# A change to a kernel

A Trainium2 kernel in raw Bass. Each change is traced through the code before it is run; then its result is given, and at the end why.

## The inputs

From the reference program:

~~~python
kernel_name = 'mk_hybrid_d1_jaxref_r8_a1f707'
~~~

The reference program's inputs, by name, type and shape:

~~~text
L0_attn_a_x: float32 [8, 512, 128]
L0_attn_a_Wq: float32 [128, 128]
L0_attn_a_Wk: float32 [128, 128]
L0_attn_a_Wv: float32 [128, 128]
L0_attn_a_g_scale: float32 []
L0_attn_b_Wq: float32 [128, 1024]
L0_attn_b_Wk: float32 [128, 1024]
L0_attn_b_Wv: float32 [128, 1024]
L0_attn_b_Wo: float32 [1024, 128]
L0_attn_b_rel_bias_table: float32 [32, 16]
L0_ffn_w_router: float32 [128, 8]
L0_ffn_w1: float32 [8, 128, 512]
L0_ffn_b1: float32 [8, 512]
L0_ffn_w2: float32 [8, 512, 128]
L0_ffn_b2: float32 [8, 128]
~~~

## The kernel

This version passes the check below. Parts that the changes do not touch are left out, as marked.

~~~python
import math
from contextlib import ExitStack
import numpy as np
# ... lines 4 to 9 stand in the diff
ACT = mybir.ActivationFunctionType
AX = mybir.AxisListType
P = 128
B, S, D = 8, 512, 128
TB = S // P
NT = B * TB
N_TOK = B * S
HEADS = 16
DA = D // HEADS
VW = 32
DH = 64
PAIRS = HEADS // 2
GROUPS = HEADS // 4
HID = 512
HC = HID // P
E_N, TOPK = 8, 2
CAP = int(1.5 * 4 * 256 * TOPK / E_N)
CT = CAP // P
N_SLOT = E_N * CAP
ROW = D + 2
LN_EPS = 1e-5
L2_EPS = 1e-12
NEWTON = 3
BUCKETS = 32
REL = 1024
WREL = S + (TB - 1) * P
# ... lines 36 to 46 stand in the diff
def wait(eng, signal, b, k):
    eng.wait_ge(signal.sem, signal.at(b, k))
class Chain:
    def __init__(self, eng, sem):
        self.eng, self.sem, self.n = eng, sem, 0
    def step(self, ins):
        self.n += 1
        ins.then_inc(self.sem, 1)
    def hold(self):
        self.eng.wait_ge(self.sem, self.n)
    def link(self, ins):
        self.step(ins)
        self.hold()
class NormSignals:
    def __init__(self, sem, tag):
        self.step = Signal(sem(f"ln_step_{tag}"), 2 * TB)
        self.var = Signal(sem(f"ln_var_{tag}"), 1)
        self.rstd = Signal(sem(f"ln_rstd_{tag}"), 1)
        self.ready = Signal(sem(f"xn_ready_{tag}"), TB)
# ... lines 66 to 68 left out
def norm_vector(nc, dve, g, sig, buf, b, out_of, free_out):
# ... lines 70 to 73 left out
    dve.sem_inc(g["passed"], 1)
# ... lines 75 to 80 left out
    for i in range(TB):
        nc.vector.tensor_scalar(out_of(i), x_res[:, b * TB + i, :], buf["moments"][:, i, 0:1],
                                buf["rstd"][:, i:i + 1], ALU.subtract, ALU.mult).then_inc(sig.ready.sem, 1)
def norm_pool(nc, pool, g, sig, buf, b):
    wait(pool, sig.var, b, 1)
    nc.gpsimd.tensor_tensor(buf["rstd"][:, :], buf["var"][:, :], g["neg_half"][:, 0:TB],
                            ALU.pow).then_inc(sig.rstd.sem, 1)
def setup(nc, g, sem):
    ident, ident_low, upper = g["ident"], g["ones"], g["upper"]
# ... lines 90 to 92 left out
    with ExitStack() as mem:
# ... lines 94 to 96 left out
        table = mem.enter_context(nc.sbuf_tensor("bias_table", [BUCKETS, HEADS], F32))
        rows = mem.enter_context(nc.sbuf_tensor("bias_rows", [HEADS, REL], F32))
        rows_ps = mem.enter_context(nc.psum_tensor("bias_rows_ps", [HEADS, REL], F32))
        block = mem.enter_context(nc.Block())
        @block.sync
        def _(sp):
# ... lines 103 to 106 left out
            for q in range(4):
                sp.dma_start(g["bias_skew"].rearrange("h p r -> h p r")[:, q * 32:q * 32 + 32, :],
                             rows[:, :].unsqueeze(1).to_broadcast([HEADS, 32, REL])).then_inc(table_out, 16)
# ... lines 110 to 112 left out
        def _(act):
# ... lines 114 to 123 left out
            for q in range(2):
                nc.scalar.activation(rows[:, q * 512:q * 512 + 512], rows_ps[:, q * 512:q * 512 + 512],
                                     ACT.Copy).then_inc(table_sb, 1)
            act.wait_ge(cleared, 16 * 10)
        @block.tensor
        def _(pe):
            pe.wait_ge(table_in, 32)
            for q in range(2):
                last = nc.tensor.matmul(rows_ps[:, q * 512:q * 512 + 512], table[:, :],
                                        onehot[:, q * 512:q * 512 + 512], start=True, stop=True)
            last.then_inc(table_ps, 1)
        @block.gpsimd
        def _(pool):
# ... lines 137 to 140 left out
            nc.gpsimd.iota(blank[:, :, ROW - 1:ROW].bitcast(I32), pattern=[[0, N_SLOT // P], [0, 1]],
                           base=N_TOK * TOPK, channel_multiplier=0).then_inc(zero_ready, 1)
            ch.step(nc.gpsimd.memset(ident[:, :], 0.0))
            ch.step(nc.gpsimd.memset(g["ones"][:, :], 1.0))
            ch.link(nc.gpsimd.memset(upper[:, :], 1.0))
            ch.step(nc.gpsimd.affine_select(out=ident[:, :], in_=ident[:, :], compare_op=ALU.not_equal,
                                            fill=1.0, base=0, pattern=[[-1, P]], channel_multiplier=1))
            ch.link(nc.gpsimd.affine_select(out=upper[:, :], in_=upper[:, :], compare_op=ALU.is_gt,
                                            fill=0.0, base=0, pattern=[[1, P]], channel_multiplier=-1))
            nc.gpsimd.memset(g["scratch"][:, :], 0.0).then_inc(g["consts_ready"], 1)
def attention_a(nc, g, sem):
    ctx = ExitStack()
    with ctx:
        def sb(name, shape, dt=F32):
            return ctx.enter_context(nc.sbuf_tensor(name, shape, dt))
        def ps(name, cols):
            return ctx.enter_context(nc.psum_tensor(name, [P, cols], F32))
        ln = NormSignals(sem, "a")
        lnb = norm_buffers(sb, "a")
        x_res = g["x_res"]
        xn = sb("xn_a", [P, TB, D])
        xT = sb("xT_a", [D, S])
# ... lines 163 to 165 left out
        norms = sb("norms", [P, TB * 2 * HEADS])
        norms_c = sb("norms_c", [P, TB * 2 * HEADS])
        inv_norms = sb("inv_norms", [P, TB * 2 * HEADS])
        newton = sb("newton", [P, TB * 2 * HEADS])
        newton2 = sb("newton2", [P, TB * 2 * HEADS])
# ... lines 171 to 173 left out
        q_stack = sb("q_stack", [P, HEADS, S], BF16)
        k_stack = sb("k_stack", [P, HEADS, S], BF16)
        v_stage = sb("v_stage", [P, TB, HEADS, DA])
        v_ext = sb("v_ext", [P, TB, HEADS, VW])
        probs = [sb(f"probs_a{n}", [P, 4, 2 * S]) for n in range(2)]
# ... lines 179 to 184 left out
        score_ps = [ps(f"score_ps{n}", 2 * S) for n in range(2)]
        aux_ps = ps("aux_ps", 2 * S)
        o_ps = ps("o_ps", S)
        t_ps = ps("t_ps", S)
# ... lines 189 to 192 left out
        xT_ready = Signal(sem("xT_ready_a"), 1)
        qk_ps = Signal(sem("qk_ps"), 1)
        v_ps = Signal(sem("v_ps"), 1)
        sq_ready = Signal(sem("sq_ready"), 1)
        v_staged = Signal(sem("v_staged"), 1)
        v_ready = Signal(sem("v_ready"), GROUPS)
# ... lines 199 to 202 left out
        rest_ready = Signal(sem("rest_ready"), 1)
# ... lines 204 to 207 left out
        NCH = 32
        AT_PE = [3, 7, 11, 17]
        AT_ACT = [5, 9, 13, 20, 23]
        s_ready = Signal(sem("s_ready"), NCH)
        p_ready = Signal(sem("p_ready"), NCH)
        av_done = Signal(sem("av_done"), 8)
# ... lines 214 to 216 left out
        res_done = Signal(sem("res_done_a"), 4)
# ... lines 218 to 220 left out
        def _(sp):
# ... lines 222 to 224 left out
            sp.dma_start(gs[:, :], g["g_scale"].to_broadcast([P, 1])).then_inc(gs_in, 16)
            sp.wait_ge(clear_a, 3)
            def parts_to_dram(b):
# ... lines 228 to 233 left out
                sp.sem_inc(g["passed_sp"], 1)
# ... lines 235 to 244 left out
            with sp.Fori(0, B - 1) as b:
                for grp in range(GROUPS):
                    wait(sp, stacks_in[grp], b, 16 * 6)
                    sp.sem_inc(g["passed_sp"], 1)
                parts_to_dram(b + 1)
                for grp in range(GROUPS):
                    wait(sp, s_ready, b, 8 * grp + 8)
                    stacks(grp)
        @block.gpsimd
        def _(pool):
# ... lines 255 to 261 left out
            def move_v(grp):
                heads = slice(4 * grp, 4 * grp + 4)
                nc.gpsimd.tensor_copy(v_ext[:, :, heads, 0:DA], v_stage[:, :, heads, :]).then_inc(v_ready.sem, 1)
# ... lines 265 to 268 left out
            with pool.Fori(0, B - 1) as b:
                norm_pool(nc, pool, g, ln, lnb, b + 1)
                wait(pool, v_staged, b + 1, 1)
                for grp in range(GROUPS):
                    wait(pool, av_done, b, 2 * grp + 2)
                    pool.sem_inc(g["passed_pool"], 1)
                    move_v(grp)
        @block.scalar
        def _(act):
# ... lines 278 to 302 left out
            def attend(b, more):
                for c in range(NCH):
# ... lines 305 to 311 left out
                    nc.scalar.activation(probs[q % 2][:, c % 4, :], score_ps[c % 2][:, :], ACT.Exp,
                                         bias=gbound[:, :], scale=gs[:, :]).then_inc(p_ready.sem, 1)
# ... lines 314 to 389 left out
        def _(pe):
            pe.wait_ge(w_in, 48)
            for n in range(3):
                last = nc.tensor.transpose(t_ps[:, n * P:(n + 1) * P], w_raw[:, n, :], g["ident"][:, :])
            last.then_inc(w_ps, 1)
            pe.wait_ge(w_ready, 1)
            def prepare(b, stage):
                if stage == 0:
                    wait(pe, ln.ready, b, TB)
                    wait(pe, lo_ready, 0, b)
                    for i in range(TB):
                        last = nc.tensor.transpose(aux_ps[:, i * P:(i + 1) * P], xn[:, i, :], g["ident"][:, :])
                    last.then_inc(xT_ps.sem, 1)
                elif stage == 1:
                    wait(pe, xT_ready, b, 1)
                    for i in range(TB):
                        last = nc.tensor.matmul(aux_ps[:, S + i * D:S + (i + 1) * D], xT[:, i * P:(i + 1) * P],
                                                w3[:, 2 * D:3 * D], start=True, stop=True)
                    last.then_inc(v_ps.sem, 1)
                elif stage == 2:
                    wait(pe, v_staged, b, 1)
                    for i in range(TB):
                        last = nc.tensor.matmul(aux_ps[:, i * 2 * D:(i + 1) * 2 * D], xT[:, i * P:(i + 1) * P],
                                                w3[:, 0:2 * D], start=True, stop=True)
                    last.then_inc(qk_ps.sem, 1)
                else:
                    wait(pe, unit_ready, b, 1)
                    for n in range(2):
                        for i in range(TB):
                            last = nc.tensor.transpose(aux_ps[:, n * S + i * P:n * S + (i + 1) * P],
                                                       qk_unit[:, i, n * D:(n + 1) * D], g["ident"][:, :])
                    last.then_inc(qkT_ps.sem, 1)
            def scores(b, c):
                q, hh = c // 4, c % 4
                grp, half = q // 2, q % 2
                head = grp * 4 + hh
                if c % 8 == 0:
                    wait(pe, stacks_in[grp], b, 16 * 6)
                if c >= 2:
                    wait(pe, p_ready, b, c - 1)
                for n in range(2):
                    kt = half * 2 + n
                    last = nc.tensor.matmul(score_ps[c % 2][:, n * S:(n + 1) * S],
                                            k_stack[:, head, kt * P:(kt + 1) * P], q_stack[:, head, :],
                                            start=True, stop=True)
                last.then_inc(s_ready.sem, 1)
            def values(b, q, part):
                grp, half, n = q // 2, q % 2, part // 2
                if part == 0:
                    wait(pe, p_ready, b, 4 * q + 4)
                    if half == 0:
                        wait(pe, v_ready, b, grp + 1)
                        if grp >= 1:
                            wait(pe, o_copied, b, grp)
                for hh in (2 * (part % 2), 2 * (part % 2) + 1):
                    last = nc.tensor.matmul(o_ps[hh * VW:(hh + 1) * VW, :],
                                            v_ext[:, half * 2 + n, grp * 4 + hh, :],
                                            probs[q % 2][:, hh, n * S:(n + 1) * S],
                                            start=(half == 0 and n == 0), stop=(half == 1 and n == 1),
                                            skip_group_check=True)
                if part == 3:
                    last.then_inc(av_done.sem, 1)
            def to_tokens(b, grp):
# ... lines 453 to 457 left out
                for i in range(TB):
                    last = nc.tensor.transpose(t_ps[:, i * P:(i + 1) * P], o_sb[:, i * P:(i + 1) * P],
# ... lines 460 to 478 left out
def route(nc, g, sem, f):
    ctx = ExitStack()
    with ctx:
        def sb(name, shape, dt=F32):
            return ctx.enter_context(nc.sbuf_tensor(f"{name}_r{f}", shape, dt))
        def ps(name, cols):
            return ctx.enter_context(nc.psum_tensor(f"{name}_r{f}", [P, cols], F32))
        ln = NormSignals(sem, f"r{f}")
        lnb = norm_buffers(sb, "n")
        rows = [sb(f"rows{k}", [P, NT, ROW]) for k in range(TOPK)]
        xn = sb("xn", [P, TB, D])
        xT = sb("xT", [D, S])
# ... lines 491 to 497 left out
        before = [wide("before0"), wide("before1")]
        rev = sb("rev", [P, E_N])
        base = sb("base", [P, E_N])
# ... lines 501 to 503 left out
        top, m1, m2, wm, tot, rtot, pos, addr, over = [slim(n) for n in
# ... lines 505 to 511 left out
        xT_ps, xT_ready = Signal(sem(f"xT_ps_r{f}"), 1), Signal(sem(f"xT_ready_r{f}"), 1)
# ... lines 513 to 525 left out
        def _(act):
            with act.Fori(0, B) as b:
                wait(act, xT_ps, b, 1)
                nc.scalar.activation(xT[:, :], T_ps[:, :], ACT.Copy).then_inc(xT_ready.sem, 1)
                for k in range(TOPK):
                    nc.scalar.activation(rows[k][:, bass.ds(b * TB, TB), 0:D], xn[:, :, :],
                                         ACT.Copy).then_inc(rows_ready.sem, 1)
                wait(act, l_ps, b, 1)
                nc.scalar.activation(logits[:, bass.ds(b * TB, TB), :],
                                     L_ps[:, :].rearrange("p (t e) -> p t e", e=E_N),
                                     ACT.Copy).then_inc(l_ready.sem, 1)
            act.wait_ge(sh_ready, 1)
            nc.scalar.activation(ex[:, :, :], shifted[:, :, :], ACT.Exp).then_inc(ex_ready, 1)
        @block.tensor
        def _(pe):
            pe.wait_ge(w_in, 16)
            with pe.Fori(0, B) as b:
                wait(pe, ln.ready, b, TB)
                wait(pe, xT_ready, 0, b)
                for i in range(TB):
                    last = nc.tensor.transpose(T_ps[:, i * P:(i + 1) * P], xn[:, i, :], g["ident"][:, :])
                last.then_inc(xT_ps.sem, 1)
                wait(pe, xT_ready, b, 1)
                wait(pe, l_ready, 0, b)
                for i in range(TB):
                    last = nc.tensor.matmul(L_ps[:, i * E_N:(i + 1) * E_N], xT[:, i * P:(i + 1) * P],
                                            w_router[:, :], start=True, stop=True)
                last.then_inc(l_ps.sem, 1)
# ... lines 554 to 559 left out
        def _(dve):
# ... lines 561 to 571 left out
            wait(dve, l_ready, 0, B)
            ch.link(V.tensor_reduce(top[:, :], logits[:, :, :], AX.X, ALU.max))
            V.tensor_tensor(shifted[:, :, :], logits[:, :, :], over_e(top), ALU.subtract).then_inc(sh_ready, 1)
# ... lines 575 to 613 left out
        def _(pool):
# ... lines 615 to 618 left out
            nc.gpsimd.iota(pair_no[:, :, :], pattern=[[P * TOPK, NT], [1, TOPK]], base=0,
                           channel_multiplier=TOPK).then_inc(iotas, 1)
            with pool.Fori(0, B) as b:
                norm_pool(nc, pool, g, ln, lnb, b)
# ... lines 623 to 629 left out
def experts(nc, g, sem, f):
    ctx = ExitStack()
    with ctx:
        def sb(name, shape, dt=F32):
            return ctx.enter_context(nc.sbuf_tensor(f"{name}_f{f}", shape, dt))
        def ps(name, cols):
            return ctx.enter_context(nc.psum_tensor(f"{name}_f{f}", [P, cols], F32))
        two = range(2)
        rows = [sb(f"rows{n}", [P, CT, ROW]) for n in two]
        w1 = [sb(f"w1{n}", [D, HID]) for n in two]
        w2 = [sb(f"w2{n}", [P, HC, D]) for n in two]
        b1 = [sb(f"b1{n}", [P, HC]) for n in two]
        b2 = [sb(f"b2{n}", [P, D]) for n in two]
        rT = sb("rT", [D, CAP])
        hT = sb("hT", [P, HC, CAP])
        o_b = [sb(f"o_b{n}", [P, CT, D]) for n in two]
        o_g = [sb(f"o_g{n}", [P, CT, D]) for n in two]
        T_ps = ps("T", S)
        H_ps = [ps(f"H{n}", S) for n in range(4)]
        O_ps = [ps(f"O{n}", S) for n in two]
        loaded = [Signal(sem(f"e_loaded{f}{n}"), 16 * 5) for n in two]
        o_ps = [Signal(sem(f"o_ps{f}{n}"), 1) for n in two]
        ob_ready = [Signal(sem(f"ob_ready{f}{n}"), 1) for n in two]
        og_ready = [Signal(sem(f"og_ready{f}{n}"), 1) for n in two]
        sent = [sem(f"e_sent{f}{n}") for n in two]
        freed = [Signal(sem(f"e_freed{f}{n}"), 1) for n in two]
# ... lines 656 to 659 left out
        def _(sp):
            prime(sp)
            with sp.Fori(0, E_N // 2) as pair:
                for n in two:
# ... lines 664 to 668 left out
                    sp.dma_start(b1[n][:, :], g["b1"].rearrange("e (c p) -> e p c", p=P)[e], allow_slow_non_contiguous=True).then_inc(loaded[n].sem, 16)
                    sp.dma_start(b2[n][:, :], g["b2"][e].unsqueeze(0).to_broadcast([P, D])).then_inc(loaded[n].sem, 16)
        @block.tensor
        def _(pe):
            with pe.Fori(0, E_N // 2) as pair:
                for n in two:
# ... lines 675 to 677 left out
                    for c in range(CT):
                        last = nc.tensor.transpose(T_ps[:, c * P:(c + 1) * P], rows[n][:, c, 0:D], g["ident"][:, :])
                    last.then_inc(rT_ps.sem, 1)
# ... lines 681 to 687 left out
                    for c in range(CT):
                        for m in range(HC):
                            last = nc.tensor.matmul(O_ps[n][:, c * D:(c + 1) * D], hT[:, m, c * P:(c + 1) * P],
                                                    w2[n][:, m, :], start=(m == 0), stop=(m == HC - 1))
                    last.then_inc(o_ps[n].sem, 1)
        @block.scalar
        def _(act):
            with act.Fori(0, E_N // 2) as pair:
                for n in two:
                    e = pair * 2 + n
                    wait(act, rT_ps, e, 1)
                    nc.scalar.activation(rT[:, :], T_ps[:, 0:CAP], ACT.Copy).then_inc(rT_ready.sem, 1)
                    wait(act, o_ps[1 - n], 0, pair + n)
                    for m in range(HC):
                        wait(act, h_ps, e, m + 1)
                        nc.scalar.activation(hT[:, m, :], H_ps[m][:, 0:CAP], ACT.Relu,
                                             bias=b1[n][:, m:m + 1]).then_inc(h_ready.sem, 1)
        @block.vector
        def _(dve):
            with dve.Fori(0, E_N // 2) as pair:
                for n in two:
                    wait(dve, freed[n], 0, pair)
                    wait(dve, o_ps[n], pair, 1)
                    wait(dve, og_ready[n], 0, pair)
                    nc.vector.tensor_tensor(o_b[n][:, :, :], O_ps[n][:, 0:CT * D].rearrange("p (c d) -> p c d", d=D),
                                            b2[n][:, :].unsqueeze(1).to_broadcast([P, CT, D]), ALU.add).then_inc(ob_ready[n].sem, 1)
                    wait(dve, ob_ready[n], pair, 1)
                    nc.vector.tensor_tensor(o_g[n][:, :, :], o_b[n][:, :, :],
                                            rows[n][:, :, D:D + 1].to_broadcast([P, CT, D]), ALU.mult).then_inc(og_ready[n].sem, 1)
        @block.gpsimd
        def _(pool):
            for e in range(E_N):
# ... lines 720 to 726 left out
                if e >= 1:
                    pool.wait_ge(sent[1 - n], 16 * CT * ((e + 1) // 2))
                    pool.sem_inc(freed[1 - n].sem, 1)
            pool.wait_ge(sent[1], 16 * CT * (E_N // 2))
def combine(nc, g, sem, f, last):
    with ExitStack() as ctx:
# ... lines 733 to 735 left out
        y_d = g["y_pairs"][f].rearrange("(b t p k) d -> b p t k d", b=B, t=TB, k=TOPK)
        @block.sync
        def _(sp):
            for b in range(B):
# ... lines 740 to 744 left out
        def _(dve):
            for b in range(B):
                dve.wait_ge(y_in, 16 * (b + 1))
                x_b = g["x_res"][:, b * TB:(b + 1) * TB, :]
                for k in range(TOPK):
                    nc.vector.tensor_tensor(x_b, x_b, y[b % 2][:, :, k, :], ALU.add).then_inc(added, 1)
                    dve.wait_ge(added, TOPK * b + k + 1)
        @block.scalar
        def _(act):
            if last:
                for b in range(B):
                    act.wait_ge(added, TOPK * (b + 1))
                    act.dma_start(g["out"].rearrange("b (t p) d -> b p t d", p=P)[b],
                                  g["x_res"][:, b * TB:(b + 1) * TB, :]).then_inc(x_out, 16)
                act.wait_ge(x_out, 16 * B)
def attention_b(nc, g, sem):
    ctx = ExitStack()
    with ctx:
        def sb(name, shape, dt=F32):
# ... lines 764 to 769 stand in the diff
        xn = sb("xn_b", [P, TB, D])
        xT = sb("xT_b", [D, S])
        wq = sb("wq", [D, HEADS * DH])
        wk = sb("wk", [D, HEADS * DH])
        wv = sb("wv", [D, HEADS * DH])
# ... lines 775 to 812 stand in the diff
            for dst, name in ((wq, "b_Wq"), (wk, "b_Wk"), (wv, "b_Wv")):
                sp.dma_start(dst[:, :], g[name]).then_inc(w_in, 16)
            sp.dma_start(wo[:, :, :], g["b_Wo"].rearrange("(n p) d -> p n d", p=P)).then_inc(w_in, 16)
            flat = g["bias_skew"].rearrange("h p r -> h (p r)")
# ... lines 817 to 1007 stand in the diff
        def sem(name):
            return ctx.enter_context(nc.semaphore(name))
        def sb(name, shape, dt=F32):
            return ctx.enter_context(nc.sbuf_tensor(name, shape, dt))
        g["x_res"] = sb("x_res", [P, NT, D])
        g["ident"] = sb("ident", [P, P])
        g["ones"] = sb("ones_sq", [P, P])
        g["upper"] = sb("upper", [P, P])
        g["neg_half"] = sb("neg_half", [P, 8])
        g["scratch"] = sb("const_flag", [P, 1])
        g["consts_ready"] = sem("consts_ready")
        g["passed"] = sem("passed")
        g["passed_sp"] = sem("passed_sp")
        g["passed_pool"] = sem("passed_pool")
        g["bias_skew"] = nc.dram_tensor("bias_skew", (HEADS, P, REL), F32, kind="Internal").ap()
        g["q_parts"] = nc.dram_tensor("q_parts", (5, DA, HEADS, S), BF16, kind="Internal").ap()
        g["k_parts"] = nc.dram_tensor("k_parts", (3, DA, HEADS, S), BF16, kind="Internal").ap()
        g["inv_rows"] = nc.dram_tensor("inv_rows", (PAIRS, 2, TB, P), F32, kind="Internal").ap()
# ... lines 1026 to 1036 left out
def bucket_onehot():
# ... lines 1038 to 1040 left out
    far = np.log(np.maximum(dist, 1).astype(np.float32) / np.float32(exact)) / np.float32(math.log(128 / exact)) * np.float32(n - exact)
# ... lines 1042 to 1048 left out
def kernel(**inputs):
# ... lines 1050 to 1062 left out
    g["out"] = nc.dram_tensor("out_0", (B, S, D), F32, kind="ExternalOutput").ap()
# ... lines 1064 to 1066 left out
~~~

## The check

Each version is built for the chip and then run in the instruction-level simulator with its race detector on. The run must end, and the outputs must be finite and agree with the reference within bounds. A version can fail by a data race, a semaphore race, a deadlock, NaN or inf, wrong values, a read of memory that it has not written, or a refusal by the build. The simulator fills memory that was never written with NaN and refuses most reads of bytes that still belong to an earlier tile.

## Change 1, to the kernel above

~~~diff
--- before.py
+++ after.py
@@ -4,6 +4,7 @@
 import concourse.bass as bass
 from concourse import mybir
 F32 = mybir.dt.float32
+F32R = mybir.dt.float32r
 BF16 = mybir.dt.bfloat16
 I32 = mybir.dt.int32
 ALU = mybir.AluOpType
@@ -36,11 +37,12 @@
 class Signal:
     BASE = 1
     made = []
-    def __init__(self, sem, per):
-        self.sem, self.per = sem, per
-        Signal.made.append(self)
+    def __init__(self, sem, per, primed=True):
+        self.sem, self.per, self.base = sem, per, self.BASE if primed else 0
+        if primed:
+            Signal.made.append(self)
     def at(self, b, k):
-        return self.BASE + b * self.per + k
+        return self.base + b * self.per + k
 def prime(eng):
     while Signal.made:
         eng.sem_inc(Signal.made.pop().sem, Signal.BASE)
@@ -764,6 +766,7 @@
             return ctx.enter_context(nc.sbuf_tensor(name, shape, dt))
         def ps(name, cols):
             return ctx.enter_context(nc.psum_tensor(name, [P, cols], F32))
+        two = range(2)
         ln = NormSignals(sem, "b")
         lnb = norm_buffers(sb, "b")
         x_res = g["x_res"]
@@ -775,38 +778,45 @@
         wo = sb("wo", [P, PAIRS, D])
         bias = sb("bias", [P, HEADS, WREL])
         v = sb("v_b", [P, TB, HEADS * DH])
-        q_one = [[sb(f"q_one{n}{s}", [P, S]) for s in range(2)] for n in range(2)]
-        kT = [sb(f"kT{n}", [P, S]) for n in range(2)]
-        biased = [sb(f"biased{n}", [P, S]) for n in range(2)]
-        top = [sb(f"top{n}", [P, TB]) for n in range(2)]
-        neg_top = [sb(f"neg_top{n}", [P, TB]) for n in range(2)]
-        probs = [sb(f"probs_b{n}", [P, TB, S]) for n in range(2)]
-        sums = [sb(f"sums{n}", [P, 2, TB]) for n in range(2)]
-        inv = [sb(f"inv{n}", [P, 2, TB]) for n in range(2)]
-        inv_row = [sb(f"inv_row{n}", [P, S]) for n in range(2)]
-        pT = [sb(f"pT{n}", [P, TB, S]) for n in range(2)]
+        q_both = [[sb(f"q_both{n}{s}", [P, S], F32R) for s in two] for n in two]
+        k_high = [[sb(f"k_high{n}{s}", [P, S], F32R) for s in two] for n in two]
+        k_rest = [[sb(f"k_rest{n}{s}", [P, S], F32R) for s in two] for n in two]
+        q_rest = [sb(f"q_rest{n}", [P, S], F32R) for n in two]
+        biased = [sb(f"biased{n}", [P, S]) for n in two]
+        top = [sb(f"top{n}", [P, TB]) for n in two]
+        neg_top = [sb(f"neg_top{n}", [P, TB]) for n in two]
+        probs = [sb(f"probs_b{n}", [P, TB, S]) for n in two]
+        sums = [sb(f"sums{n}", [P, 2, TB]) for n in two]
+        inv = [sb(f"inv{n}", [P, 2, TB]) for n in two]
+        inv_row = [sb(f"inv_row{n}", [P, S]) for n in two]
+        pT = [sb(f"pT{n}", [P, TB, S]) for n in two]
         ctxT = sb("ctxT", [P, PAIRS, S])
-        s_ps = [ps(f"s_ps{n}", S) for n in range(2)]
-        p_ps = [ps(f"p_ps{n}", S) for n in range(2)]
+        s_ps = [ps(f"s_ps{n}", S) for n in two]
+        p_ps = [ps(f"p_ps{n}", S) for n in two]
         o_ps = ps("o_psb", S)
-        q_ps = [ps(f"q_ps{n}", S) for n in range(2)]
+        q_ps = [ps(f"q_ps{n}", S) for n in two]
         y_ps = ps("y_ps", S)
         w_in, bias_in = sem("wb_in"), sem("bias_in")
-        clear_b = sem("clear_b")
         xT_ps, xT_ready = Signal(sem("xT_ps_b"), 1), Signal(sem("xT_ready_b"), 1)
         v_ps, v_ready = Signal(sem("v_ps_b"), 2 * TB), Signal(sem("v_ready_b"), 2 * TB)
         qk_ps = Signal(sem("qk_ps_b"), 2 * PAIRS)
-        q_ready, k_ready = Signal(sem("q_ready_b"), 2 * PAIRS), Signal(sem("k_ready_b"), PAIRS)
+        high_ready = Signal(sem("high_ready"), 4 * PAIRS)
+        rest_ready = Signal(sem("rest_ready_b"), 3 * PAIRS)
+        halves_in = [Signal(sem(f"halves_in{n}"), 16 * 6 * PAIRS // 2) for n in two]
         NQ = HEADS * TB
         s_ready, biased_ready = Signal(sem("s_ready_b"), NQ), Signal(sem("biased_ready"), NQ)
         neg_ready = Signal(sem("neg_ready"), NQ)
         p_ready = Signal(sem("p_ready_b"), NQ)
         pT_ps, pT_ready = Signal(sem("pT_ps"), NQ), Signal(sem("pT_ready"), NQ)
         av_done = Signal(sem("av_done_b"), PAIRS)
-        inv_ready, inv_out, inv_in = Signal(sem("inv_ready"), PAIRS), Signal(sem("inv_out"), 16 * PAIRS), Signal(sem("inv_in"), 32 * PAIRS)
+        inv_ready = Signal(sem("inv_ready"), PAIRS)
+        inv_out = Signal(sem("inv_out"), 16 * PAIRS, primed=False)
+        inv_in = Signal(sem("inv_in"), 32 * PAIRS, primed=False)
         ctx_ready = Signal(sem("ctx_ready"), PAIRS)
         y_done, res_done = Signal(sem("y_done_b"), 1), Signal(sem("res_done_b"), 1)
         block = ctx.enter_context(nc.Block())
+        def other(s):
+            return slice((1 - s) * DH, (2 - s) * DH)
         @block.sync
         def _(sp):
             prime(sp)
@@ -817,191 +827,299 @@
             for h in range(HEADS):
                 row = flat[h, P - 1:P - 1 + P * (REL - 1)].rearrange("(p r) -> p r", r=REL - 1)[:, 0:WREL]
                 sp.dma_start(bias[:, h, :], row).then_inc(bias_in, 16)
-            with sp.Fori(0, B) as b:
-                for n in range(PAIRS):
-                    wait(sp, inv_ready, b, n + 1)
-                    row = g["inv_rows"][n]
-                    sp.dma_start(row.rearrange("s t p -> p s t"), inv[n % 2][:, :, :], allow_slow_non_contiguous=True).then_inc(inv_out.sem, 16)
-                    wait(sp, inv_out, b, 16 * (n + 1))
-                    sp.sem_inc(g["passed_sp"], 1)
-                    if n >= 2:
-                        wait(sp, ctx_ready, b, n - 1)
-                    else:
-                        wait(sp, ctx_ready, 0, b * PAIRS)
-                    for s in range(2):
-                        sp.dma_start(inv_row[n % 2][s * DH:(s + 1) * DH, :],
-                                     row[s].rearrange("t p -> (t p)").unsqueeze(0).to_broadcast([DH, S])).then_inc(inv_in.sem, 16)
-                    wait(sp, inv_in, b, 32 * (n + 1))
-                    sp.sem_inc(g["passed_sp"], 1)
+            def halves(b, n):
+                m = n % 2
+                wait(sp, rest_ready, b, 3 * n + 1)
+                sp.sem_inc(g["passed_sp"], 1)
+                for s in two:
+                    own = other(1 - s)
+                    sp.dma_start(q_both[m][s][other(s), :].bitcast(F32), q_rest[m][own, :].bitcast(F32)).then_inc(halves_in[m].sem, 16)
+                wait(sp, rest_ready, b, 3 * n + 3)
+                sp.sem_inc(g["passed_sp"], 1)
+                for s in two:
+                    own = other(1 - s)
+                    for t in (k_high, k_rest):
+                        sp.dma_start(t[m][s][other(s), :].bitcast(F32), t[m][s][own, :].bitcast(F32)).then_inc(halves_in[m].sem, 16)
+            halves(0, 0)
+            with sp.Fori(0, B - 1) as b:
+                for n in range(1, PAIRS):
+                    halves(b, n)
+                halves(b + 1, 0)
+            for n in range(1, PAIRS):
+                halves(B - 1, n)
         @block.gpsimd
         def _(pool):
-            for n in range(2):
-                nc.gpsimd.memset(q_one[n][0][DH:P, :], 0.0).then_inc(clear_b, 1)
-                pool.wait_ge(clear_b, 2 * n + 1)
-                nc.gpsimd.memset(q_one[n][1][0:DH, :], 0.0).then_inc(clear_b, 1)
-                pool.wait_ge(clear_b, 2 * n + 2)
-            with pool.Fori(0, B) as b:
-                norm_pool(nc, pool, g, ln, lnb, b)
+            def inverse_rows(b, n):
+                wait(pool, inv_ready, b, n + 1)
+                pool.sem_inc(g["passed_pool"], 1)
+                row = g["inv_rows"][n]
+                pool.dma_start(row.rearrange("s t p -> p s t"), inv[n % 2][:, :, :], allow_slow_non_contiguous=True).then_inc(inv_out.sem, 16)
+                wait(pool, inv_out, b, 16 * (n + 1))
+                pool.sem_inc(g["passed_pool"], 1)
+                if n >= 2:
+                    wait(pool, ctx_ready, b, n - 1)
+                else:
+                    wait(pool, ctx_ready, 0, b * PAIRS)
+                pool.sem_inc(g["passed_pool"], 1)
+                for s in two:
+                    pool.dma_start(inv_row[n % 2][s * DH:(s + 1) * DH, :],
+                                   row[s].rearrange("t p -> (t p)").unsqueeze(0).to_broadcast([DH, S])).then_inc(inv_in.sem, 16)
+            norm_pool(nc, pool, g, ln, lnb, 0)
+            with pool.Fori(0, B - 1) as b:
+                for n in range(PAIRS):
+                    inverse_rows(b, n)
+                    if n == 0:
+                        norm_pool(nc, pool, g, ln, lnb, b + 1)
+            for n in range(PAIRS):
+                inverse_rows(B - 1, n)
         @block.tensor
         def _(pe):
             pe.wait_ge(w_in, 64)
-            pe.wait_ge(clear_b, 4)
-            with pe.Fori(0, B) as b:
+            def rows_T(b, done):
                 wait(pe, ln.ready, b, TB)
-                wait(pe, res_done, 0, b)
+                wait(pe, res_done, 0, done)
                 for i in range(TB):
                     last = nc.tensor.transpose(y_ps[:, i * P:(i + 1) * P], xn[:, i, :], g["ident"][:, :])
                 last.then_inc(xT_ps.sem, 1)
-                wait(pe, xT_ready, b, 1)
-                for m in range(2 * TB):
-                    i, half = m // 2, m % 2
-                    if m >= 2:
-                        wait(pe, v_ready, b, m - 1)
-                    nc.tensor.matmul(q_ps[m % 2][:, :], xT[:, i * P:(i + 1) * P], wv[:, half * S:(half + 1) * S],
-                                     start=True, stop=True).then_inc(v_ps.sem, 1)
-                def project(n):
-                    if n == 0:
-                        wait(pe, v_ready, b, 2 * TB)
+            def make_v(b, m, first=False):
+                if m == 0 and not first:
+                    wait(pe, rest_ready, b - 1, 3 * PAIRS - 2)
+                elif m == 1 and not first:
+                    wait(pe, rest_ready, b - 1, 3 * PAIRS)
+                elif m == TB and not first:
+                    wait(pe, rest_ready, b, 1)
+                elif m == TB + 1 and not first:
+                    wait(pe, rest_ready, b, 3)
+                elif m >= 2:
+                    wait(pe, v_ready, b, m - 1)
+                i, half = m % TB, m // TB
+                nc.tensor.matmul(q_ps[m % 2][:, :], xT[:, i * P:(i + 1) * P], wv[:, half * S:(half + 1) * S],
+                                 start=True, stop=True).then_inc(v_ps.sem, 1)
+            def project(b, n, first=False):
+                for part, w in enumerate((wq, wk)):
+                    if n == 0 and not first:
+                        wait(pe, v_ready, b, TB - 1 + part)
+                    elif n <= 1:
+                        wait(pe, v_ready, b, 2 * TB - 1 + part)
+                        if n == 1:
+                            wait(pe, rest_ready, b, 1 + 2 * part)
                     else:
-                        wait(pe, q_ready, b, 2 * n)
-                    nc.tensor.matmul(q_ps[0][:, :], wq[:, n * P:(n + 1) * P], xT[:, :], start=True, stop=True).then_inc(qk_ps.sem, 1)
-                    if n > 0:
-                        wait(pe, k_ready, b, n)
-                    nc.tensor.matmul(q_ps[1][:, :], wk[:, n * P:(n + 1) * P], xT[:, :], start=True, stop=True).then_inc(qk_ps.sem, 1)
-                def scores(h, i):
-                    n, s, c = h // 2, h % 2, h * TB + i
-                    if i == 0:
-                        wait(pe, q_ready, b, 2 * n + 2)
-                        wait(pe, k_ready, b, n + 1)
-                    if c >= 2:
-                        wait(pe, biased_ready, b, c - 1)
-                    nc.tensor.matmul(s_ps[c % 2][:, :], q_one[n % 2][s][:, i * P:(i + 1) * P], kT[n % 2][:, :],
-                                     start=True, stop=True).then_inc(s_ready.sem, 1)
-                def turn(h, kt):
-                    c = h * TB + kt
+                        wait(pe, rest_ready, b, 3 * (n - 1) + 1 + 2 * part)
+                    nc.tensor.matmul(q_ps[part][:, :], w[:, n * P:(n + 1) * P], xT[:, :],
+                                     start=True, stop=True).then_inc(qk_ps.sem, 1)
+            def scores(b, h, i):
+                n, s, c = h // 2, h % 2, h * TB + i
+                if i == 0 and s == 0:
+                    wait(pe, high_ready, b, 4 * n + 4)
+                    wait(pe, halves_in[n % 2], b, 16 * 6 * (n // 2 + 1))
+                if c >= 2:
+                    wait(pe, biased_ready, b, c - 1)
+                else:
+                    wait(pe, biased_ready, 0, b * NQ)
+                q_i = q_both[n % 2][s][:, i * P:(i + 1) * P]
+                nc.tensor.matmul(s_ps[c % 2][:, :], q_i, k_high[n % 2][s][:, :], start=True, stop=False)
+                nc.tensor.matmul(s_ps[c % 2][:, :], q_i, k_rest[n % 2][s][:, :], start=False, stop=True).then_inc(s_ready.sem, 1)
+            def turn(b, h, kt):
+                c = h * TB + kt
+                if kt == 0:
                     wait(pe, p_ready, b, (h + 1) * TB)
-                    if c >= 2:
-                        wait(pe, pT_ready, b, c - 1)
-                    for i in range(TB):
-                        last = nc.tensor.transpose(p_ps[c % 2][:, i * P:(i + 1) * P],
-                                                   probs[h % 2][:, i, kt * P:(kt + 1) * P], g["ident"][:, :])
-                    last.then_inc(pT_ps.sem, 1)
-                def values(n):
-                    wait(pe, pT_ready, b, (2 * n + 2) * TB)
-                    if n >= 1:
-                        wait(pe, ctx_ready, b, n)
-                    for kt in range(TB):
-                        for s in range(2):
-                            h = 2 * n + s
-                            last = nc.tensor.matmul(o_ps[s * DH:(s + 1) * DH, :], v[:, kt, h * DH:(h + 1) * DH],
-                                                    pT[s][:, kt, :], start=(kt == 0), stop=(kt == TB - 1),
-                                                    skip_group_check=True)
-                    last.then_inc(av_done.sem, 1)
-                project(0)
+                if c >= 2:
+                    wait(pe, pT_ready, b, c - 1)
+                else:
+                    wait(pe, pT_ready, 0, b * NQ)
+                for i in range(TB):
+                    last = nc.tensor.transpose(p_ps[c % 2][:, i * P:(i + 1) * P],
+                                               probs[h % 2][:, i, kt * P:(kt + 1) * P], g["ident"][:, :])
+                last.then_inc(pT_ps.sem, 1)
+            def values(b, n):
+                wait(pe, pT_ready, b, (2 * n + 2) * TB)
+                if n >= 1:
+                    wait(pe, ctx_ready, b, n)
+                for kt in range(TB):
+                    for s in two:
+                        h = 2 * n + s
+                        last = nc.tensor.matmul(o_ps[s * DH:(s + 1) * DH, :], v[:, kt, h * DH:(h + 1) * DH],
+                                                pT[s][:, kt, :], start=(kt == 0), stop=(kt == TB - 1),
+                                                skip_group_check=True)
+                last.then_inc(av_done.sem, 1)
+            def batch(b, more):
                 for h in range(HEADS + 1):
-                    if h < HEADS and h % 2 == 0 and h > 0:
-                        pass
                     for i in range(TB):
                         if h < HEADS:
-                            scores(h, i)
+                            scores(b, h, i)
+                        if i == 0 and h % 2 == 1 and h >= 3:
+                            values(b, (h - 3) // 2)
                         if h >= 1:
-                            turn(h - 1, i)
-                    if h % 2 == 1 and h < HEADS - 1:
-                        project((h + 1) // 2)
-                    if h % 2 == 0 and h >= 2:
-                        values(h // 2 - 1)
+                            turn(b, h - 1, i)
+                        if i == 1 and h % 2 == 0:
+                            if h // 2 + 1 < PAIRS:
+                                project(b, h // 2 + 1)
+                            elif h == HEADS - 2 and more:
+                                project(b + 1, 0)
+                        if i == 3 and h == 12 and more:
+                            rows_T(b + 1, b)
+                        if h == 13 and more:
+                            if i == 0:
+                                wait(pe, xT_ready, b + 1, 1)
+                            make_v(b + 1, i)
+                values(b, PAIRS - 1)
+                if more:
+                    for m in range(TB, 2 * TB):
+                        make_v(b + 1, m)
                 wait(pe, ctx_ready, b, PAIRS)
                 for i in range(TB):
                     for n in range(PAIRS):
                         last = nc.tensor.matmul(y_ps[:, i * D:(i + 1) * D], ctxT[:, n, i * P:(i + 1) * P], wo[:, n, :],
                                                 start=(n == 0), stop=(n == PAIRS - 1))
                 last.then_inc(y_done.sem, 1)
+            rows_T(0, 0)
+            wait(pe, xT_ready, 0, 1)
+            for m in range(2 * TB):
+                make_v(0, m, first=True)
+            project(0, 0, first=True)
+            with pe.Fori(0, B - 1) as b:
+                batch(b, True)
+            batch(B - 1, False)
         @block.scalar
         def _(act):
-            act.wait_ge(clear_b, 4)
-            with act.Fori(0, B) as b:
+            def copy_xT(b):
                 wait(act, xT_ps, b, 1)
                 nc.scalar.activation(xT[:, :], y_ps[:, :], ACT.Copy).then_inc(xT_ready.sem, 1)
-                for m in range(2 * TB):
-                    i, half = m // 2, m % 2
-                    wait(act, v_ps, b, m + 1)
-                    nc.scalar.activation(v[:, i, half * S:(half + 1) * S], q_ps[m % 2][:, :], ACT.Copy).then_inc(v_ready.sem, 1)
-                def queries(n):
-                    wait(act, qk_ps, b, 2 * n + 1)
-                    if n >= 2:
-                        wait(act, s_ready, b, 2 * (n - 1) * TB)
-                    for s in range(2):
-                        r = slice(s * DH, (s + 1) * DH)
-                        nc.scalar.activation(q_one[n % 2][s][r, :], q_ps[0][r, :], ACT.Copy,
-                                             scale=1.0 / math.sqrt(DH)).then_inc(q_ready.sem, 1)
-                queries(0)
+            def copy_v(b, m):
+                wait(act, v_ps, b, m + 1)
+                i, half = m % TB, m // TB
+                nc.scalar.activation(v[:, i, half * S:(half + 1) * S], q_ps[m % 2][:, :], ACT.Copy).then_inc(v_ready.sem, 1)
+            def high(b, n, before):
+                wait(act, s_ready, *before)
+                wait(act, qk_ps, b, 2 * n + 1)
+                for s in two:
+                    nc.scalar.activation(q_both[n % 2][s][:, :], q_ps[0][:, :], ACT.Copy,
+                                         scale=1.0 / math.sqrt(DH)).then_inc(high_ready.sem, 1)
+                wait(act, qk_ps, b, 2 * n + 2)
+                for s in two:
+                    nc.scalar.activation(k_high[n % 2][s][:, :], q_ps[1][:, :], ACT.Copy).then_inc(high_ready.sem, 1)
+            def exps(b, h, i):
+                c = h * TB + i
+                wait(act, neg_ready, b, c + 1)
+                if i == 0:
+                    if h >= 2:
+                        wait(act, pT_ps, b, (h - 1) * TB)
+                    if h % 2 == 0:
+                        if h >= 4:
+                            wait(act, inv_ready, b, h // 2 - 1)
+                        else:
+                            wait(act, inv_ready, 0, b * PAIRS)
+                nc.scalar.activation(probs[h % 2][:, i, :], biased[c % 2][:, :], ACT.Exp,
+                                     bias=neg_top[h % 2][:, i:i + 1],
+                                     accum_out=sums[(h // 2) % 2][:, h % 2, i:i + 1]).then_inc(p_ready.sem, 1)
+            def copy_pT(b, h, kt):
+                c = h * TB + kt
+                wait(act, pT_ps, b, c + 1)
+                if kt == 0:
+                    if h >= 2:
+                        wait(act, av_done, b, h // 2)
+                    else:
+                        wait(act, av_done, 0, b * PAIRS)
+                nc.scalar.activation(pT[h % 2][:, kt, :], p_ps[c % 2][:, :], ACT.Copy).then_inc(pT_ready.sem, 1)
+            def batch(b, more):
                 for h in range(HEADS + 1):
                     for i in range(TB):
                         if h < HEADS:
-                            c = h * TB + i
-                            wait(act, neg_ready, b, c + 1)
+                            exps(b, h, i)
+                        if h >= 1:
+                            copy_pT(b, h - 1, i)
+                        if i == 2 and h % 2 == 0:
+                            n = h // 2 + 1
+                            if n < PAIRS:
+                                high(b, n, (b, (2 * n - 2) * TB) if n >= 2 else (0, b * NQ))
+                            elif h == HEADS - 2 and more:
+                                high(b + 1, 0, (b, 14 * TB))
+                        if h == 13 and more:
                             if i == 0:
-                                if h >= 2:
-                                    wait(act, pT_ps, b, (h - 1) * TB)
-                            if i == 0 and h % 2 == 0 and h >= 4:
-                                wait(act, inv_ready, b, h // 2 - 1)
-                            nc.scalar.activation(probs[h % 2][:, i, :], biased[c % 2][:, :], ACT.Exp,
-                                                 bias=neg_top[h % 2][:, i:i + 1],
-                                                 accum_out=sums[(h // 2) % 2][:, h % 2, i:i + 1]).then_inc(p_ready.sem, 1)
-                        if h >= 1:
-                            c = (h - 1) * TB + i
-                            wait(act, pT_ps, b, c + 1)
-                            if h >= 3:
-                                wait(act, av_done, b, (h - 1) // 2)
-                            nc.scalar.activation(pT[(h - 1) % 2][:, i, :], p_ps[c % 2][:, :], ACT.Copy).then_inc(pT_ready.sem, 1)
-                    if h % 2 == 1 and h < HEADS - 1:
-                        queries((h + 1) // 2)
+                                copy_xT(b + 1)
+                                wait(act, av_done, b, PAIRS // 2)
+                            else:
+                                copy_v(b + 1, i - 1)
+                            if i == 3:
+                                copy_v(b + 1, 3)
+                if more:
+                    wait(act, av_done, b, PAIRS)
+                    for m in range(TB, 2 * TB):
+                        copy_v(b + 1, m)
+            copy_xT(0)
+            for m in range(2 * TB):
+                copy_v(0, m)
+            high(0, 0, (0, 0))
+            with act.Fori(0, B - 1) as b:
+                batch(b, True)
+            batch(B - 1, False)
         @block.vector
         def _(dve):
             dve.wait_ge(bias_in, 16 * HEADS)
-            with dve.Fori(0, B) as b:
+            def norm(b):
                 norm_vector(nc, dve, g, ln, lnb, b, lambda i: xn[:, i, :], lambda: wait(dve, xT_ps, 0, b))
-                def keys(n):
-                    wait(dve, qk_ps, b, 2 * n + 2)
-                    if n >= 2:
-                        wait(dve, s_ready, b, 2 * (n - 1) * TB)
-                    nc.vector.tensor_copy(kT[n % 2][:, :], q_ps[1][:, :]).then_inc(k_ready.sem, 1)
-                def finish(n):
-                    wait(dve, av_done, b, n + 1)
-                    wait(dve, inv_in, b, 32 * (n + 1))
-                    nc.vector.tensor_tensor(ctxT[:, n, :], o_ps[:, :], inv_row[n % 2][:, :], ALU.mult).then_inc(ctx_ready.sem, 1)
-                keys(0)
+            def rests(b, n, before):
+                m = n % 2
+                wait(dve, high_ready, b, 4 * n + 2)
+                wait(dve, halves_in[m], *before)
+                nc.vector.scalar_tensor_tensor(out=q_rest[m][:, :], in0=q_ps[0][:, :], scalar=1.0 / math.sqrt(DH),
+                                               in1=q_both[m][0][:, :].bitcast(F32), op0=ALU.mult,
+                                               op1=ALU.subtract).then_inc(rest_ready.sem, 1)
+                wait(dve, high_ready, b, 4 * n + 4)
+                for s in two:
+                    nc.vector.tensor_tensor(k_rest[m][s][:, :], q_ps[1][:, :], k_high[m][s][:, :].bitcast(F32),
+                                            ALU.subtract).then_inc(rest_ready.sem, 1)
+            def largest(b, h, i):
+                c = h * TB + i
+                if c >= 2:
+                    wait(dve, p_ready, b, c - 1)
+                else:
+                    wait(dve, p_ready, 0, b * NQ)
+                wait(dve, s_ready, b, c + 1)
+                dve.sem_inc(g["passed"], 1)
+                off = (TB - 1 - i) * P
+                nc.vector.tensor_tensor_reduce(out=biased[c % 2][:, :], in0=s_ps[c % 2][:, :],
+                                               in1=bias[:, h, off:off + S], scale=1.0, scalar=-3.0e38,
+                                               op0=ALU.add, op1=ALU.max,
+                                               accum_out=top[h % 2][:, i:i + 1]).then_inc(biased_ready.sem, 1)
+                wait(dve, biased_ready, b, c + 1)
+                nc.vector.tensor_scalar(neg_top[h % 2][:, i:i + 1], top[h % 2][:, i:i + 1], -1.0, None,
+                                        ALU.mult).then_inc(neg_ready.sem, 1)
+            def invert(b, n):
+                wait(dve, p_ready, b, (2 * n + 2) * TB)
+                nc.vector.reciprocal(inv[n % 2][:, :, :], sums[n % 2][:, :, :]).then_inc(inv_ready.sem, 1)
+            def finish(b, n):
+                wait(dve, inv_in, b, 32 * (n + 1))
+                if n == 0:
+                    wait(dve, y_done, 0, b)
+                wait(dve, av_done, b, n + 1)
+                nc.vector.tensor_tensor(ctxT[:, n, :], o_ps[:, :], inv_row[n % 2][:, :], ALU.mult).then_inc(ctx_ready.sem, 1)
+            def batch(b, more):
                 for h in range(HEADS):
                     for i in range(TB):
-                        c = h * TB + i
-                        wait(dve, s_ready, b, c + 1)
-                        if c >= 2:
-                            wait(dve, p_ready, b, c - 1)
-                        dve.sem_inc(g["passed"], 1)
-                        off = (TB - 1 - i) * P
-                        nc.vector.tensor_tensor_reduce(out=biased[c % 2][:, :], in0=s_ps[c % 2][:, :],
-                                                       in1=bias[:, h, off:off + S], scale=1.0, scalar=-3.0e38,
-                                                       op0=ALU.add, op1=ALU.max,
-                                                       accum_out=top[h % 2][:, i:i + 1]).then_inc(biased_ready.sem, 1)
-                        wait(dve, biased_ready, b, c + 1)
-                        nc.vector.tensor_scalar(neg_top[h % 2][:, i:i + 1], top[h % 2][:, i:i + 1], -1.0, None,
-                                                ALU.mult).then_inc(neg_ready.sem, 1)
-                    if h % 2 == 1 and h < HEADS - 1:
-                        keys((h + 1) // 2)
-                    if h % 2 == 1:
-                        n = h // 2
-                        wait(dve, p_ready, b, (h + 1) * TB)
-                        if n >= 2:
-                            wait(dve, inv_out, b, 16 * (n - 1))
-                        else:
-                            wait(dve, inv_out, 0, b * inv_out.per)
-                        nc.vector.reciprocal(inv[n % 2][:, :, :], sums[n % 2][:, :, :]).then_inc(inv_ready.sem, 1)
-                        if n >= 1:
-                            finish(n - 1)
-                finish(PAIRS - 1)
+                        largest(b, h, i)
+                        if i == 0 and h % 2 == 0 and h >= 2:
+                            invert(b, h // 2 - 1)
+                        if i == 1 and h % 2 == 1 and h >= 3:
+                            finish(b, (h - 3) // 2)
+                        if i == 3 and h % 2 == 0:
+                            n = h // 2 + 1
+                            if n < PAIRS:
+                                rests(b, n, (b, 16 * 6 * ((n - 2) // 2 + 1)) if n >= 2 else (0, b * halves_in[1].per))
+                            elif h == HEADS - 2 and more:
+                                rests(b + 1, 0, (b, halves_in[0].per))
+                    if h == 3 and more:
+                        norm(b + 1)
+                invert(b, PAIRS - 1)
+                finish(b, PAIRS - 1)
                 wait(dve, y_done, b, 1)
                 x_b = x_res[:, bass.ds(b * TB, TB), :]
                 nc.vector.tensor_tensor(x_b, x_b, y_ps[:, :].rearrange("p (t d) -> p t d", d=D), ALU.add).then_inc(res_done.sem, 1)
+            norm(0)
+            rests(0, 0, (0, 0))
+            with dve.Fori(0, B - 1) as b:
+                batch(b, True)
+            batch(B - 1, False)
 def build(nc, g):
     ctx = ExitStack()
     with ctx:
~~~

### Trace

1. The hunks in order.
- `F32R` is added.
- `Signal` gets `primed` and a per-object `base`.
- Buffers: `q_one` (4 × 2048 B) and `kT` (2 × 2048 B) go. `q_both`, `k_high`, `k_rest` (4 tiles each) and `q_rest` (2 tiles) come, all F32R.
- Semaphores: `clear_b`, `q_ready`, `k_ready` go. `high_ready`, `rest_ready_b`, `halves_in[0..1]` come. `inv_out` and `inv_in` become unprimed.
- SP now runs `halves`. Pool takes over the `inv_rows` DMAs.
- PE, ACT and DVE are pipelined across batches, through `q_ps`, `y_ps`, `xT`, `v`.

2. Space. x_res 16384, three squares 1536, xn and xT 4096, wq/wk/wv 12288, wo 4096, bias 16·896·4 = 57344, v 16384, the F32R tiles 14·2048 = 28672, biased 4096, probs 16384, inv_row 4096, pT 16384, ctxT 16384. The sum is 198144 bytes, plus a few hundred bytes of small tiles. About 208 KiB (212992) is usable, so over 14000 bytes remain. PSUM is 2+2+1+2+1 = 8 banks, exactly full as before.

3. Arithmetic of the split. `other(0)` is 64..127 and `other(1)` is 0..63; `own = other(1 - s)` is head s's own half. `q_both[m][s]` holds rounded q in its own half and `q_rest` of that head in the other. `k_high` and `k_rest` hold the same values in both halves. The two matmuls give (q_high+q_rest)·k_high + (q_high+q_rest)·k_rest. The 1/8 scale is exact and used in both ACT and DVE. The values should match closely, and no half keeps the other head's numbers once the DMAs land.

4. Does a `halves` DMA overwrite bytes still being read? The q copy waits `3n+1`, after DVE's read of all of `q_both[m][0]`; DVE had waited `high_ready` 4n+2, so `q_both[m][1]` is written too. The k copies wait `3n+3`, after both `k_rest` writes and both `k_high` reads. Closed.

5. Reuse two pairs later. `high(b,n)` waits `s_ready` at (2n-2)·TB: for n=2 that is 8, heads 0 and 1. For n=1 it waits b·NQ. For `high(b+1,0)` it waits 14·TB = 56, heads 0..13, and pair 6 was the last user of slot 0. `q_rest` is guarded by `halves_in`: n=2 waits 96, n=6 waits 288, the next batch's n=0 waits 384 = `16*6*PAIRS//2`. Each is a full total.

6. Can increments of two pairs mix in `halves_in[m]`? The Trainium skill's page "DMA: Bandwidth & Descriptors" warns that a shared semaphore can reach a total through a later DMA. SP issues pair n+2 only after `rests(n+2)`, which waited for pair n's full total. PE's wait for pair n precedes scores 2n, and DVE reaches `rests(n+2)` at h=2n+2, after consuming those scores. No mixing.

7. `inv_in` now has no Pool wait. Can pair n+1 start with pair n unlanded? Pool needs `inv_ready` n+2, from `invert(n+1)` at h=2n+4; `finish(n)`, at h=2n+3, first waits 32(n+1). The last, `invert(7)`, follows `finish(6)` at h=15, and next batch's `invert(0)` follows `finish(7)`. The same chain covers the dropped `inv_out` wait before `inv[n%2]` is rewritten: `finish(n-2)` implies `inv_in`, issued after Pool's `inv_out` wait. DRAM rows are likewise read before the next batch writes them. With base 0, both counts start right.

8. `q_ps`. First batch: make_v m=2..7 waits v_ready m-1; `project(0,0)` waits 7 and 8. `project(b,1)` waits v_ready 7/8 and rest_ready 1/3. `project(b,7)` waits 19/21. For the next batch, make_v m=0 waits 22 and m=1 waits 24, the last `rests` reads of q_ps[0] and q_ps[1]. m=2,3 wait 1,2. `project(b+1,0)` waits 3 and 4. m=4 waits rest_ready 1, m=5 waits 3, m=6 waits v_ready 5. ACT's own reads precede `high_ready`, which DVE awaited. No two engines use a `q_ps` bank without a wait between them.

9. `v`. Half 0 is columns 0..511, heads 0..7, overwritten at h=13 after `av_done` 4, pairs 0..3. Half 1 waits `av_done` 8. The reader `values(b+1,0)` follows `project(b+1,1)`, which waited v_ready 8. Closed.

10. `xT`, `xn` and `y_ps`. The last `xT` reader, `project(b,7)`, is at h=12 i=1; ACT saw its `qk_ps` in `high(b,7)` before `copy_xT(b+1)` at h=13. `norm(b+1)` waits xT_ps b+1 transposes through its lambda, so `xn` is free. `rows_T(b+1,b)` waits res_done b, all earlier batches. The output matmul on `y_ps` follows the xT_ready wait at h=13. `ctxT` is guarded by `y_done` at n=0.

11. Softmax buffers. `biased[c%2]` is guarded by p_ready c-1, `s_ps` by biased_ready c-1, `p_ps` by pT_ready c-1, each with a b·NQ wait for c<2. `pT` head 2 waits av_done 1, `values(0)`; head 14 waits 7. `probs` waits pT_ps (h-1)·TB. `sums` waits inv_ready n-1, or b·PAIRS for h<4. `o_ps` is freed by ctx_ready n, and across batches by the ctx_ready 8 wait.

12. Is there a cycle? At h=3, PE does scores(3,0), then values(0), which needs pT_ready 8, copied by ACT at h=2. ACT's copy_pT(2,0) needs that values(0). DVE's finish(0) at h=3 i=1 needs inv_in 32, which Pool sends after invert(0) at h=2. `norm(b+1)` at the end of h=3 needs Pool's rstd, and Pool is then in `norm_pool(b+1)`. At h=13, PE's make_v(2) at i=2 needs ACT's copy_v(0) at i=1, whose inputs PE has issued; make_v(3) needs copy_v(1) at i=2, after scores(13,2) and turn(12,2), already issued. At h=14, project at i=1, high at i=2, rests at i=3 follow in order. At the tail, make_v 4..7 and copy_v match, then ctx_ready 8. No cycle.

13. Operand legality. `scalar_tensor_tensor` has one PSUM and one SBUF input at partition 0. `bitcast(F32)` on both DMA sides avoids a cast, which the skill's DMA page allows only from GpSimd. Both score matmul operands are F32R, 512 columns, one bank. Compute instructions write F32R first, and the DMAs move already rounded bits. Whether the build accepts an F32R operand partly filled by an F32-typed DMA is something the Trainium skill does not say. The new name `high_ready` could only clash with a name in omitted lines.

14. Weighing. No fault was met. The riskiest new access is the rewrite of `inv[n % 2]` and `inv_row` without a direct DMA wait, closed by `wait(dve, inv_in, b, 32 * (n + 1))` in `finish`. The remaining doubt is a build refusal over F32R data arriving by DMA. The forecast is a pass.

Verdict before the run: it passes the check (chance of passing: 77 in 100).

### Result

The version passed the check.

## Why change 1 passed

A near version deadlocked:

~~~text
DeadlockException: Deadlock detected!
simulate(): machine quiescent with 21 timeline(s) still parked — deadlock:
  core 0 I-2478: parked on SemWait { wait: SyncWait { sync_type: semaphore, id: 198, ant_name: Some("rest_ready_b"), wait_mode: sem_ge_reg, wait_value: None, wait_reg: Some("SP_tmp_2475") }, receive_overhead_ns: 0 }
  core 0 I-2666: parked on SemWait { wait: SyncWait { sync_type: semaphore, id: 208, ant_name: Some("inv_ready"), wait_mode: sem_ge_reg, wait_value: None, wait_reg: Some("Pool_tmp_2663") }, receive_overhead_ns: 8 }
[cut]
~~~

From that version to this one:

~~~diff
--- before.py
+++ after.py
@@ -869,5 +869,5 @@
                 for n in range(PAIRS):
                     inverse_rows(b, n)
-                    if n == 1:
+                    if n == 0:
                         norm_pool(nc, pool, g, ln, lnb, b + 1)
             for n in range(PAIRS):
~~~

One place where the change can break is the position of `norm_pool(nc, pool, g, ln, lnb, b + 1)` in Pool's in-order stream. DVE calls `norm(b + 1)` after head 3 (`if h == 3 and more:`). Its output scaling reads `buf["rstd"]`, which `norm_pool` writes. The wait on `sig.rstd` itself lies in left-out lines.

With `if n == 0:`, Pool needs only `inv_ready` 1 first. `invert(b, 0)` gives that at h=2, before DVE stops.

In the near version, `if n == 1:` puts `inverse_rows(b, 1)` first. It waits for `inv_ready` 2, from `invert(b, 1)` at h=4. DVE cannot reach h=4 without `rstd`, and Pool cannot write `rstd` before that wait passes.

I-2666 is Pool parked on `inv_ready`. I-2478, SP on `rest_ready_b`, fits as a follower: DVE has done `rests` for pairs 1 and 2, and pair 3 comes at h=4. The register values are not printed and DVE's line is cut, so the exact waits are likely ones. The deciding rule comes from the code: the increment that meets a wait must not stand behind the waiter's own blocked work.

The trace in hindsight. Step 12 decided it: "Pool is then in `norm_pool(b+1)`", which holds because `inverse_rows(b, 0)` needs only `invert(0)` at h=2. It did not quote `if n == 0:`, and its `rstd` wait rests on left-out lines of `norm_vector`. The recount agrees: 198144 bytes, `halves_in` totals 96, 288 and 384, `rest_ready` waits 19/21 and 22/24. Step 14 named the `inv` and `inv_row` reuse as riskiest; that closes too, but the near run points to Pool's ordering instead. The pass settles the doubt of steps 13 and 14 about a build refusal of F32R tiles partly filled by DMA, and step 13's doubt about a name clash. It settles nothing about the chip.

To carry over. When work for the next batch is moved into a running pipeline, compare its place on both engines: no wait ahead of the producer may need an increment that the consumer issues only after it blocks on that producer.
